# A change to a kernel

A Trainium2 kernel in Tile for eight cores. Each change is traced through the code before it is run; then its result is given, and at the end why.

## The inputs

From the reference program:

~~~python
kernel_name = 'mk_conv_preact_d2_conv_nhwc384_e50372'
~~~

The reference program's inputs, by name, type and shape, before any split over the cores:

~~~text
x: bfloat16 [16, 56, 56, 384]
L0_conv_w_h: bfloat16 [384, 384]
L0_conv_b_h: bfloat16 [384]
L0_conv_w_c: bfloat16 [384, 384]
L0_conv_b_c: bfloat16 [384]
L0_conv_w_r1: bfloat16 [384, 96]
L0_conv_b_r1: bfloat16 [96]
L0_conv_w_r2: bfloat16 [96, 1152]
L0_conv_b_r2: bfloat16 [1152]
L0_conv_w_p: bfloat16 [384, 384]
L0_conv_b_p: bfloat16 [384]
~~~

## The kernel

This version passes the check below.

~~~python
import numpy as np
import ml_dtypes
from concourse import bass, mybir
from concourse.libnrt import PhysicalAddress, logical_to_physical_core_id
from concourse.replica_groups import get_dma_mask_from_physical
BF = mybir.dt.bfloat16
F32 = mybir.dt.float32
ALU = mybir.AluOpType
ACTF = mybir.ActivationFunctionType
AX = mybir.AxisListType
G = [list(range(8))]
C = 384
HW = 3136
P = 112
NT = 28
T = 4
NG = NT // T
W0S = (0, 119, 247)
W1S = (138, 266, 384)
SLOTS = (
    [(0, 16 * k, 1, k) for k in range(3)]
    + [(0, 48 + 16 * k, 7, k) for k in range(3)]
    + [(0, 96 + 16 * k, 3, k) for k in range(2)]
    + [(1, 0, 3, 2)]
    + [(1, 16 + 16 * k, 5, k) for k in range(3)]
    + [(1, 64 + 16 * k, 0, k) for k in range(2)]
    + [(1, 96 + 16 * k, 4, k) for k in range(2)]
    + [(2, 0, 0, 2), (2, 32, 4, 2)]
)
SHIFT = (-2, -1, 0, 1, 2, 1, 0, -1)
EDGES = (
    (0, 0, 96, -1),
    (0, 96, 128, 1),
    (1, 0, 64, 1),
    (1, 64, 96, -2),
    (1, 96, 128, 2),
    (2, 0, 32, -2),
    (2, 32, 64, 2),
)
def input_shard_spec():
    return {"x": (("core_a", "core_b", "hbm"), None, None, None)}
def _bf(a):
    return np.ascontiguousarray(a).astype(ml_dtypes.bfloat16)
def _consts():
    b5 = np.zeros((P, 113), np.float32)
    for o in range(P):
        lo, hi = max(o % 56 - 2, 0), min(o % 56 + 2, 55)
        for i in range(lo, hi + 1):
            b5[o - o % 56 + i, o] = 60 // (hi - lo + 1)
    b5[:, 112] = 1.0
    ind = np.zeros((P, 3), np.float32)
    ind[:, 0] = 1.0
    ind[:56, 1] = 1.0
    ind[56:, 2] = 1.0
    ch = np.arange(C)
    gm = (ch[:, None] // 12 == ch[None, :] // 12).astype(np.float32)
    d = ch[:, None] - ch[None, :]
    c20 = ((d >= -10) & (d <= 9)).astype(np.float32)
    c20p = np.zeros((128, 3, 147), np.float32)
    for k in range(3):
        c20p[:, k, : W1S[k] - W0S[k]] = c20[128 * k : 128 * k + 128, W0S[k] : W1S[k]]
    perm = np.zeros((C, C), np.float32)
    for s, p0, res, k in SLOTS:
        for i in range(16):
            perm[8 * (16 * k + i) + res, 128 * s + p0 + i] = 1.0
    em = np.zeros((C, 5), np.float32)
    for c in range(C):
        s = SHIFT[c % 8]
        em[c, 4] = abs(s) / 56.0
        rows = {1: (3,), 2: (2, 3), -1: (0,), -2: (0, 1), 0: ()}[s]
        for r in rows:
            em[c, r] = 1.0 / HW
    def nat(a):
        return a.reshape(3, 128, -1).transpose(1, 0, 2)
    bfs = dict(b5=b5, ind=ind, gm=nat(gm), c20=c20p, perm=nat(perm), ident=np.eye(128, dtype=np.float32))
    return {k: _bf(v) for k, v in bfs.items()}, nat(em).astype(np.float32)
def low_bits(mask, n, rot=0):
    e = [i for i in range(16) if mask >> i & 1]
    e = [e[(rot + k) % len(e)] for k in range(n)]
    return sum(1 << i for i in e)
def kernel(tc, ins, outs):
    nc = tc.nc
    x, out = ins["x"], outs[0]
    V, A, PE = nc.vector, nc.scalar, nc.tensor
    pid = nc.sync.partition_id()
    S = 3
    E = 2
    NE = 8
    xd = x.rearrange("i h w c -> i (h w) c").rearrange("i (n p) c -> i p n c", p=P)
    ov = out.rearrange("i h w c -> (i h w) c").rearrange("(r i n p) c -> r i p n c", r=8, i=2, p=P)
    oa = out.rearrange("i h w c -> (i h w) c").rearrange("(r i n p) c -> i p r n c", r=8, i=2, p=P)
    cbf, emf = _consts()
    from contextlib import ExitStack
    with ExitStack() as es:
        cp = es.enter_context(tc.sbuf_pool(name="const", bufs=1))
        xp = es.enter_context(tc.sbuf_pool(name="xin", bufs=2))
        tp = es.enter_context(tc.sbuf_pool(name="xT", bufs=1))
        sp = es.enter_context(tc.sbuf_pool(name="S", bufs=1))
        yp = es.enter_context(tc.sbuf_pool(name="y", bufs=1))
        wp_ = es.enter_context(tc.sbuf_pool(name="work", bufs=2))
        sm = es.enter_context(tc.sbuf_pool(name="small", bufs=2))
        s1 = es.enter_context(tc.sbuf_pool(name="small1", bufs=1))
        rp = es.enter_context(tc.sbuf_pool(name="recv", bufs=1))
        pt = es.enter_context(tc.psum_pool(name="pt", bufs=2))
        pg = es.enter_context(tc.psum_pool(name="pg", bufs=1))
        pp = es.enter_context(tc.psum_pool(name="pp", bufs=2))
        pb = es.enter_context(tc.psum_pool(name="pb", bufs=1))
        pn = es.enter_context(tc.psum_pool(name="pn", bufs=1))
        xtiles = {}
        def load(i, g, eng):
            t = xp.tile([P, T, C], BF, name="xin")
            eng.dma_start(out=t[:], in_=xd[i][:, g * T : (g + 1) * T, :])
            xtiles[i, g] = t
        cst = {}
        for n in ("ident", "ind", "gm", "perm", "b5", "c20"):
            a = cbf[n]
            t = cp.tile(list(a.shape), BF, name=f"c_{n}")
            h = nc.inline_tensor(a, name=f"cd_{n}")
            nc.scalar.dma_start(out=t[:], in_=h[:])
            cst[n] = t
        em = cp.tile([128, 3, 5], F32, name="em")
        nc.scalar.dma_start(out=em[:], in_=nc.inline_tensor(emf, name="cd_em")[:])
        ident = cst["ident"]
        wt = {}
        for n, key in (("wh", "L0_conv_w_h"), ("wc", "L0_conv_w_c"), ("wp", "L0_conv_w_p")):
            t = cp.tile([128, 3, C], BF, name=n)
            nc.gpsimd.dma_start(out=t[:], in_=ins[key].rearrange("(k p) j -> p k j", p=128))
            wt[n] = t
        wr1 = cp.tile([128, 3, 96], BF, name="wr1")
        nc.gpsimd.dma_start(out=wr1[:], in_=ins["L0_conv_w_r1"].rearrange("(k p) j -> p k j", p=128))
        wr2 = cp.tile([96, 3 * C], BF, name="wr2")
        nc.gpsimd.dma_start(out=wr2[:], in_=ins["L0_conv_w_r2"][:, :])
        bias = {}
        for n, key in (("bh", "L0_conv_b_h"), ("bc", "L0_conv_b_c")):
            t = cp.tile([128, 3], BF, name=n)
            nc.gpsimd.dma_start(out=t[:], in_=ins[key].rearrange("(k p) -> p k", p=128))
            bias[n] = t
        br1 = cp.tile([96, 1], BF, name="br1")
        nc.gpsimd.dma_start(out=br1[:], in_=ins["L0_conv_b_r1"].rearrange("(p o) -> p o", o=1))
        br2 = cp.tile([128, 3, 3], BF, name="br2")
        nc.gpsimd.dma_start(out=br2[:], in_=ins["L0_conv_b_r2"].rearrange("(m p k) -> p m k", p=128, k=3))
        bp = cp.tile([1, C], BF, name="bp")
        nc.gpsimd.dma_start(out=bp[:], in_=ins["L0_conv_b_p"].rearrange("(o c) -> o c", o=1))
        br1f = cp.tile([96, 1], F32, name="br1f")
        V.tensor_copy(br1f[:], br1[:])
        ones = cp.tile([1, 128], BF, name="ones")
        V.memset(ones[:], 1.0)
        pbias = cp.tile([128, 3], F32, name="pbias")
        V.scalar_tensor_tensor(pbias[:], bias["bh"][:], 2.0, bias["bc"][:], op0=ALU.mult, op1=ALU.add)
        wcT = cp.tile([128, 3, C], BF, name="wcT")
        whT0 = cp.tile([128, 3, C], BF, name="whT0")
        whTs = cp.tile([128, 3, C], BF, name="whTs")
        V.memset(whT0[:], 0.0)
        V.memset(whTs[:], 0.0)
        def weight_prep():
            for kj in range(3):
                ps = pt.tile([128, C], BF, name="pt")
                for kc in range(3):
                    PE.transpose(ps[:, kc * 128 : kc * 128 + 128], wt["wc"][:, kc, kj * 128 : kj * 128 + 128], ident[:])
                A.copy(wcT[:, kj, :], ps[:])
                ps = pt.tile([128, C], BF, name="pt")
                for kc in range(3):
                    PE.transpose(ps[:, kc * 128 : kc * 128 + 128], wt["wh"][:, kc, kj * 128 : kj * 128 + 128], ident[:])
                pv = ps[:].rearrange("p (i e) -> p e i", e=8)
                w0 = whT0[:, kj, :].rearrange("p (i e) -> p e i", e=8)
                for e in (2, 6):
                    V.tensor_copy(w0[:, e, :], pv[:, e, :])
                for s, p0, res, k in SLOTS:
                    V.tensor_copy(whTs[:, kj, 128 * s + p0 : 128 * s + p0 + 16], pv[:, res, 16 * k : 16 * k + 16])
        def split(src, shape, name, n=2):
            hl = sm.tile(shape + [2], BF, name=name)
            lo = sm.tile(shape, F32, name=name + "l")
            idx = (slice(None),) * len(shape)
            V.tensor_copy(hl[idx + (0,)], src)
            V.tensor_tensor(lo[:], src, hl[idx + (0,)], op=ALU.subtract)
            V.tensor_copy(hl[idx + (1,)], lo[:])
            return hl
        Sx = [sp.tile([128, HW], BF, name=f"S{s}") for s in range(3)]
        V.memset(Sx[2][:], 0.0)
        V.memset(Sx[2][64:65, :], 1.0)
        V.memset(Sx[2][96:97, :], 1.0)
        xT = [tp.tile([128, 3, HW], BF, name="xT")] * 2
        y = [yp.tile([P, NT, C], BF, name=f"y{i}") for i in range(2)]
        q2 = [yp.tile([128, 3, NG, T * 113], BF, name="q")] * 2
        st = {}
        def stage_a(i):
            gram = pg.tile([128, 3, 133], F32, name="gram")
            for g in range(NG):
                load(i, g, nc.sync)
                xt = xtiles[i, g]
                for kt in range(3):
                    ps = pt.tile([128, T * P], BF, name="pt")
                    for t in range(T):
                        n = g * T + t
                        xb = xt[:, t, kt * 128 : kt * 128 + 128]
                        PE.transpose(ps[:, t * P : (t + 1) * P], xb, ident[:P, :P])
                        first = n == 0 and kt == 0
                        last = n == NT - 1
                        PE.matmul(gram[:, kt, 0:128], xb, xb, start=first, stop=last, skip_group_check=True)
                        PE.matmul(gram[:, kt, 128:129], xb, cst["ind"][:, 0:1], start=False, stop=last, skip_group_check=True)
                        if n == 0:
                            PE.matmul(gram[:, kt, 129:131], xb, cst["ind"][:, 1:3], start=False, stop=True, skip_group_check=True)
                        if last:
                            PE.matmul(gram[:, kt, 131:133], xb, cst["ind"][:, 1:3], start=False, stop=True, skip_group_check=True)
                    dst = xT[i][:, kt, g * T * P : (g + 1) * T * P]
                    if (g * 3 + kt) % 2:
                        V.tensor_copy(dst, ps[:])
                    else:
                        A.copy(dst, ps[:])
            for n, (s, p0, res, k) in enumerate(SLOTS):
                sh = SHIFT[res] * 56
                src = xT[i][res : 128 : 8, k, :]
                dst = Sx[s][p0 : p0 + 16, :]
                eng = nc.sync if n % 2 else nc.gpsimd
                if sh > 0:
                    eng.dma_start(out=dst[:, sh:], in_=src[:, : HW - sh])
                else:
                    eng.dma_start(out=dst[:, : HW + sh], in_=src[:, -sh:])
            cs = sm.tile([128, 3, 2], F32, name="cs")
            junk = s1.tile([128, 128], F32, name="junk")
            for kt in range(3):
                V.scalar_tensor_tensor(junk[:], gram[:, kt, 0:128], 1.0 / HW, ident[:], op0=ALU.mult, op1=ALU.mult, accum_out=cs[:, kt, 1:2])
            V.tensor_scalar(cs[:, :, 0:1], gram[:, :, 128:129], 1.0 / HW, None, op0=ALU.mult)
            ee = sm.tile([128, 3, 4], F32, name="ee")
            V.tensor_tensor(ee[:], gram[:, :, 129:133], em[:, :, 0:4], op=ALU.mult)
            es_ = sm.tile([128, 3], F32, name="es")
            V.tensor_reduce(es_[:], ee[:], axis=AX.X, op=ALU.add)
            csl = split(cs[:], [128, 3, 2], "csl")
            ps = pt.tile([128, 3, 4], F32, name="pt")
            for m in range(3):
                for k in range(3):
                    if abs(k - m) <= 1:
                        PE.matmul(ps[:, m, :], cst["gm"][:, k, m * 128 : m * 128 + 128], csl[:, k].rearrange("p a b -> p (a b)"),
                                  start=(m == 0 and k == 0), stop=True, skip_group_check=True)
            gs = sm.tile([128, 3, 2], F32, name="gs")
            V.tensor_reduce(gs[:], ps[:].rearrange("p m (a b) -> p m a b", a=2), axis=AX.X, op=ALU.add)
            V.tensor_scalar(gs[:], gs[:], 1.0 / 12, None, op0=ALU.mult)
            mrd = sm.tile([128, 3, 3], F32, name="mrd")
            V.tensor_copy(mrd[:, :, 0], gs[:, :, 0])
            var = sm.tile([128, 3], F32, name="var")
            V.tensor_tensor(var[:], gs[:, :, 0], gs[:, :, 0], op=ALU.mult)
            V.tensor_tensor(var[:], gs[:, :, 1], var[:], op=ALU.subtract)
            V.tensor_scalar(var[:], var[:], 0.0, 1e-5, op0=ALU.max, op1=ALU.add)
            A.activation(var[:], var[:], ACTF.Sqrt)
            V.reciprocal(mrd[:, :, 1], var[:])
            d = sm.tile([128, 3], F32, name="d")
            V.tensor_tensor(d[:], cs[:, :, 0], gs[:, :, 0], op=ALU.subtract)
            e2 = sm.tile([128, 3], F32, name="e2")
            V.tensor_tensor(e2[:], gs[:, :, 0], em[:, :, 4], op=ALU.mult)
            V.tensor_tensor(e2[:], es_[:], e2[:], op=ALU.subtract)
            V.tensor_tensor(mrd[:, :, 2], d[:], e2[:], op=ALU.subtract)
            u = sm.tile([128, 3, 2], BF, name="u")
            V.tensor_tensor(u[:, :, 0], mrd[:, :, 2], mrd[:, :, 1], op=ALU.mult)
            V.tensor_tensor(u[:, :, 1], d[:], mrd[:, :, 1], op=ALU.mult)
            pl = pt.tile([128, 3, 2], F32, name="pt")
            for m in range(3):
                for w, col in (("wh", 0), ("wc", 1)):
                    for k in range(3):
                        PE.matmul(pl[:, m, col : col + 1], wt[w][:, k, m * 128 : m * 128 + 128], u[:, k, col : col + 1],
                                  start=(m == 0 and k == 0 and col == 0), stop=(k == 2), skip_group_check=True)
            pls = sm.tile([128, 3, 2], F32, name="pls")
            V.tensor_copy(pls[:], pl[:])
            pool = sm.tile([128, 3], F32, name="pool")
            V.scalar_tensor_tensor(pool[:], pls[:, :, 0], 2.0, pls[:, :, 1], op0=ALU.mult, op1=ALU.add)
            poolb = sm.tile([128, 3], BF, name="poolb")
            V.tensor_tensor(poolb[:], pool[:], pbias[:], op=ALU.add)
            ps1 = pt.tile([96, 1], F32, name="pt")
            for k in range(3):
                PE.matmul(ps1[:], wr1[:, k, :], poolb[:, k : k + 1], start=(k == 0), stop=(k == 2))
            h1 = sm.tile([96, 1], BF, name="h1")
            A.activation(h1[:], ps1[:], ACTF.Gelu, bias=br1f[:])
            ps2 = pt.tile([128, 3, 3], F32, name="pt")
            w2v = wr2[:].rearrange("p (m c k) -> p m k c", m=3, k=3)
            for m in range(3):
                for k in range(3):
                    PE.matmul(ps2[:, m, k : k + 1], w2v[:, m, k, :], h1[:], start=(m == 0 and k == 0), stop=True, skip_group_check=True)
            lg = sm.tile([128, 3, 3], F32, name="lg")
            V.tensor_tensor(lg[:], ps2[:], br2[:], op=ALU.add)
            mx = sm.tile([128, 3], F32, name="mx")
            V.tensor_reduce(mx[:], lg[:], axis=AX.X, op=ALU.max)
            V.tensor_tensor(lg[:], lg[:], mx[:].unsqueeze(2).to_broadcast([128, 3, 3]), op=ALU.subtract)
            A.activation(lg[:], lg[:], ACTF.Exp)
            V.tensor_reduce(mx[:], lg[:], axis=AX.X, op=ALU.add)
            V.reciprocal(mx[:], mx[:])
            a2 = sm.tile([128, 3], F32, name="a2")
            V.tensor_tensor(a2[:], lg[:, :, 2], mx[:], op=ALU.mult)
            a01 = sm.tile([128, 3], F32, name="a01")
            V.tensor_tensor(a01[:], lg[:, :, 0], lg[:, :, 1], op=ALU.add)
            V.tensor_tensor(a01[:], a01[:], mx[:], op=ALU.mult)
            wa01 = s1.tile([128, 3, C], BF, name="wa01")
            wa2 = s1.tile([128, 3, C], BF, name="wa2")
            for k in range(3):
                V.tensor_scalar(wa01[:, k], wt["wp"][:, k], a01[:, k : k + 1], None, op0=ALU.mult)
                A.mul(wa2[:, k], wt["wp"][:, k], a2[:, k : k + 1])
            mrl = split(mrd[:, :, 0:2], [128, 3, 2], "mrl")
            ps3 = pt.tile([128, 3, 4], F32, name="pt")
            for m in range(3):
                for k in range(3):
                    PE.matmul(ps3[:, m, :], cst["perm"][:, k, m * 128 : m * 128 + 128], mrl[:, k].rearrange("p a b -> p (a b)"),
                              start=(m == 0 and k == 0), stop=(k == 2), skip_group_check=True)
            ms = sm.tile([128, 3, 2], F32, name="ms")
            V.tensor_reduce(ms[:], ps3[:].rearrange("p m (a b) -> p m a b", a=2), axis=AX.X, op=ALU.add)
            for s, p0, p1, sh in EDGES:
                n = abs(sh) * 56
                dst = Sx[s][p0:p1, 0:n] if sh > 0 else Sx[s][p0:p1, HW - n :]
                V.tensor_copy(dst, ms[p0:p1, s, 0:1].to_broadcast([p1 - p0, n]))
            Wx = sm.tile([128, 3, C], BF, name="Wx")
            Ws = sm.tile([128, 3, C], BF, name="Ws")
            for m in range(3):
                pw = pp.tile([128, C], F32, name="P")
                for k in range(3):
                    PE.matmul(pw[:], wcT[:, k, m * 128 : m * 128 + 128], wa2[:, k], start=(k == 0), stop=False)
                for k in range(3):
                    PE.matmul(pw[:], whT0[:, k, m * 128 : m * 128 + 128], wa01[:, k], start=False, stop=(k == 2))
                A.mul(Wx[:, m], pw[:], mrd[:, m, 1:2])
                V.tensor_tensor(Wx[:, m, m * 128 : m * 128 + 128], Wx[:, m, m * 128 : m * 128 + 128], ident[:], op=ALU.add)
                pw = pp.tile([128, C], F32, name="P")
                for k in range(3):
                    PE.matmul(pw[:], whTs[:, k, m * 128 : m * 128 + 128], wa01[:, k], start=(k == 0), stop=(k == 2))
                V.tensor_scalar(Ws[:, m], pw[:], ms[:, m, 1:2], None, op0=ALU.mult)
            nm = sm.tile([128, 3, 2], F32, name="nm")
            V.tensor_scalar(nm[:, :, 0], mrd[:, :, 0], -1.0, None, op0=ALU.mult)
            V.tensor_scalar(nm[:, :, 1], ms[:, :, 0], -1.0, None, op0=ALU.mult)
            nml = split(nm[:], [128, 3, 2], "nml")
            bv = sm.tile([128, 3, 2], F32, name="bv")
            t1 = sm.tile([128, 3], F32, name="t1")
            V.tensor_tensor(bv[:, :, 0], bias["bh"][:], a01[:], op=ALU.mult)
            V.tensor_tensor(t1[:], bias["bc"][:], a2[:], op=ALU.mult)
            V.tensor_tensor(bv[:, :, 0], bv[:, :, 0], t1[:], op=ALU.add)
            V.tensor_tensor(bv[:, :, 1], pls[:, :, 0], a01[:], op=ALU.mult)
            V.tensor_tensor(t1[:], pls[:, :, 1], a2[:], op=ALU.mult)
            V.tensor_tensor(bv[:, :, 1], bv[:, :, 1], t1[:], op=ALU.add)
            V.tensor_tensor(bv[:, :, 1], bv[:, :, 1], bv[:, :, 0], op=ALU.add)
            bvl = split(bv[:], [128, 3, 2], "bvl")
            pv_ = pt.tile([1, C], F32, name="pt")
            n = 0
            for k in range(3):
                for b in range(2):
                    PE.matmul(pv_[:], bvl[:, k, 1, b : b + 1], wt["wp"][:, k], start=(n == 0), stop=(n == 5))
                    n += 1
            vrow = s1.tile([1, C], F32, name="vrow")
            V.tensor_tensor(vrow[:], pv_[:], bp[:], op=ALU.add)
            gv = sm.tile([1, 32], F32, name="gv")
            V.tensor_reduce(gv[:], vrow[:].rearrange("p (g e) -> p g e", e=12), axis=AX.X, op=ALU.add)
            gvr = s1.tile([1, 32, 12], F32, name="gvr")
            V.tensor_scalar(gvr[:], gv[:].unsqueeze(2).to_broadcast([1, 32, 12]), 1.0 / 12, None, op0=ALU.mult)
            gvf = gvr[:].rearrange("p g e -> p (g e)")
            pr = pt.tile([1, C], F32, name="pt")
            n = 0
            for k in range(3):
                for b in range(2):
                    PE.matmul(pr[:], bvl[:, k, 0, b : b + 1], wt["wp"][:, k], start=(n == 0), stop=False)
                    PE.matmul(pr[:], nml[:, k, 0, b : b + 1], Wx[:, k], start=False, stop=False)
                    PE.matmul(pr[:], nml[:, k, 1, b : b + 1], Ws[:, k], start=False, stop=(n == 5))
                    n += 1
            brow = s1.tile([1, C], F32, name="brow")
            V.tensor_tensor(brow[:], pr[:], bp[:], op=ALU.add)
            V.tensor_tensor(brow[:], brow[:], gvf, op=ALU.subtract)
            bhi = s1.tile([1, C], BF, name="bhi")
            V.tensor_copy(bhi[:], brow[:])
            V.tensor_tensor(brow[:], brow[:], bhi[:], op=ALU.subtract)
            V.tensor_copy(Ws[64:65, 2, :], bhi[:])
            V.tensor_copy(Ws[96:97, 2, :], brow[:])
            gvh = s1.tile([1, 2, C], BF, name="gvh")
            V.tensor_copy(gvh[:, 0], gvf)
            V.tensor_tensor(gvr[:].rearrange("p g e -> p (g e)"), gvf, gvh[:, 0], op=ALU.subtract)
            V.tensor_copy(gvh[:, 1], gvf)
            mb_ = s1.tile([128, 3, 2, P], BF, name="mb_")
            for k in range(3):
                V.tensor_copy(mb_[:, k], nml[:, k, 0, :].unsqueeze(2).to_broadcast([128, 2, P]))
            pm = pt.tile([P, C], F32, name="pt")
            for b in range(2):
                PE.matmul(pm[:], ones[:, 0:P], gvh[:, b], start=(b == 0), stop=False, skip_group_check=True)
            pc = pp.tile([128, 3], F32, name="P")
            for m in range(3):
                for b in range(2):
                    PE.matmul(pc[:, m : m + 1], gvh[:, b, m * 128 : m * 128 + 128], ones[:, 0:1], start=(m == 0 and b == 0), stop=True, skip_group_check=True)
            pm2 = pp.tile([P, C], F32, name="P")
            for m in range(3):
                for b in range(2):
                    PE.matmul(pm2[:, m * 128 : m * 128 + 128], mb_[:, m, b], ident[:], start=(m == 0 and b == 0), stop=True, skip_group_check=True)
            m2b = sm.tile([P, C], F32, name="m2b")
            V.tensor_copy(m2b[:], pm[:])
            V.tensor_tensor(m2b[:], m2b[:], pm2[:], op=ALU.subtract)
            nm2 = sm.tile([128, 3], F32, name="nm2")
            V.tensor_tensor(nm2[:], nm[:, :, 0], pc[:], op=ALU.subtract)
            st[i] = dict(Wx=Wx, Ws=Ws, m2b=m2b, nm2=nm2)
        def stage_b(i, g):
            d = st[i]
            sq = wp_.tile([P, T, C], BF, name="sq")
            for t in range(T):
                n = g * T + t
                tok = slice(n * P, (n + 1) * P)
                ps = pp.tile([P, C], F32, name="P")
                for k in range(3):
                    PE.matmul(ps[:], xT[i][:, k, tok], d["Wx"][:, k], start=(k == 0), stop=False)
                PE.matmul(ps[:], Sx[0][:, tok], d["Ws"][:, 0], start=False, stop=False)
                PE.matmul(ps[:], Sx[1][:, tok], d["Ws"][:, 1], start=False, stop=False)
                PE.matmul(ps[:], Sx[2][0:97, tok], d["Ws"][0:97, 2], start=False, stop=True)
                A.activation(sq[:, t], ps[:], ACTF.Square)
                V.tensor_tensor(y[i][:, n], ps[:], d["m2b"][:], op=ALU.add)
            for k in range(3):
                pq = pb.tile([128, T, 113], F32, name="b5")
                for t in range(T):
                    PE.matmul(pq[:, t], sq[:, t, k * 128 : k * 128 + 128], cst["b5"][:], start=(t == 0), stop=True, skip_group_check=True)
                dst = q2[i][:, k, g, :]
                if k == 1:
                    V.tensor_scalar(dst, pq[:].rearrange("p t n -> p (t n)"), 1.0 / 60, None, op0=ALU.mult)
                else:
                    A.mul(dst, pq[:].rearrange("p t n -> p (t n)"), 1.0 / 60)
        def stage_v(i):
            d = st[i]
            ss = sm.tile([128, 3, 1], F32, name="ss")
            qv = q2[i][:].rearrange("p k g (t n) -> p k (g t) n", n=113)
            for k in range(3):
                V.tensor_reduce(ss[:, k], qv[:, k, :, 112], axis=AX.X, op=ALU.add)
            ssl = split(ss[:, :, 0], [128, 3], "ssl")
            ps = pt.tile([128, 3, 2], F32, name="pt")
            for m in range(3):
                for k in range(3):
                    if abs(k - m) <= 1:
                        PE.matmul(ps[:, m, :], cst["gm"][:, k, m * 128 : m * 128 + 128], ssl[:, k],
                                  start=(m == 0 and k == 0), stop=True, skip_group_check=True)
            v2 = sm.tile([128, 3], F32, name="v2")
            V.tensor_reduce(v2[:], ps[:], axis=AX.X, op=ALU.add)
            V.tensor_scalar(v2[:], v2[:], 60.0 / (12 * HW), 1e-5, op0=ALU.mult, op1=ALU.add)
            V.reciprocal(v2[:], v2[:])
            c2 = sm.tile([128, 3, 147], BF, name="c2")
            for k in range(3):
                V.tensor_scalar(c2[:, k], cst["c20"][:, k], v2[:, k : k + 1], None, op0=ALU.mult)
            d["c2"] = c2
        def stage_c(i, g):
            d = st[i]
            s2 = wp_.tile([128, 3, T * P], BF, name="s2")
            for k in range(3):
                pq = pb.tile([128, T, P], F32, name="b5")
                for t in range(T):
                    PE.matmul(pq[:, t], y[i][:, g * T + t, k * 128 : k * 128 + 128], cst["b5"][:, 0:P], start=(t == 0), stop=True, skip_group_check=True)
                A.activation(s2[:, k], pq[:].rearrange("p t n -> p (t n)"), ACTF.Square, bias=d["nm2"][:, k : k + 1], scale=1.0 / 60)
            rt_ = wp_.tile([P, T, C], BF, name="ratio")
            for t in range(T):
                nd = []
                for w in range(2):
                    ps = pn.tile([P, C], F32, name=f"nd{w}")
                    for k in range(3):
                        if w == 0:
                            lhs = s2[:, k, t * P : (t + 1) * P]
                        else:
                            lhs = q2[i][:, k, g, t * 113 : t * 113 + P]
                        PE.matmul(ps[:, W0S[k] : W1S[k]], lhs, d["c2"][:, k, 0 : W1S[k] - W0S[k]], start=(k == 0), stop=(k == 2), skip_group_check=True)
                    nd.append(ps)
                den = s1.tile([P, C], F32, name="den")
                V.reciprocal(den[:], nd[1][:])
                V.scalar_tensor_tensor(rt_[:, t], nd[0][:], 1e-36, den[:], op0=ALU.max, op1=ALU.mult)
            V.tensor_scalar(rt_[:], rt_[:], 1.0, None, op0=ALU.min)
            yt = y[i][:, g * T : (g + 1) * T]
            nc.gpsimd.tensor_tensor(yt, rt_[:], yt, op=ALU.add)
        rts = [rp.tile([P, 7, E * C], BF, name=f"rt{j}") for j in range(S)]
        def exchange(cc, k):
            data, cred = cc.sems[:S], cc.sems[S:]
            j = k % S
            i, g = divmod(k, NT // E)
            rt = rts[j]
            mine = y[i][:, g * E : (g + 1) * E, :]
            for arm in tc.SwitchCoreId([mybir.EngineType.Pool], n=128):
                r = arm.logical % 8
                base = arm.logical - r
                PA = [PhysicalAddress.from_phys(logical_to_physical_core_id(base + q, arm.node_id_4, trn_type="TRN2")) for q in range(8)]
                if r:
                    if k >= S:
                        cc.wait_inc(cred[j], 1, acquire_for_writing=[rt[:, r - 1]], block_collective=True)
                    m = get_dma_mask_from_physical(arm.pa.phys, PA[0].phys)
                    cc.remote_dma(rt[:, r - 1], mine.rearrange("p t c -> p (t c)"), remote_sem=data[j], pid=PA[0].pnc,
                                  routing_id=PA[0].rid, dma_engine_mask=low_bits(m, NE))
                else:
                    if k == 0:
                        cc.wait_entry_barrier(synchronizes=[rt[:]])
                    if k >= S:
                        for q in range(1, 8):
                            m = get_dma_mask_from_physical(arm.pa.phys, PA[q].phys)
                            cc.remote_sem_update(cred[j], pid=PA[q].pnc, routing_id=PA[q].rid,
                                                 dma_engine_mask=low_bits(m, 1, q), release=[rt[:]])
                    cc.wait_inc(data[j], 7 * NE, acquire=[rt[:]])
            with tc.If(pid == 0):
                for e in range(E):
                    nc.sync.dma_start(out=oa[i][:, 1:, g * E + e, :], in_=rt[:, :, e * C : (e + 1) * C])
                nc.sync.dma_start(out=ov[0][i][:, g * E : (g + 1) * E, :], in_=mine)
        weight_prep()
        stage_a(0)
        for g in range(NG):
            stage_b(0, g)
        stage_v(0)
        with tc.collective(replica_groups=G, shared_outs=[t[:] for t in rts], sems=2 * S) as cc:
            for i in range(2):
                for g in range(NG):
                    if i:
                        stage_c(1, g)
                    else:
                        stage_c(0, g)
                    for e in range(T // E):
                        exchange(cc, (i * NG + g) * (T // E) + e)
                    if i == 0 and g == 0:
                        stage_a(1)
                if i == 0:
                    for g in range(NG):
                        stage_b(1, g)
                    stage_v(1)
~~~

## The check

Each version is built for the chip and then run in the instruction-level simulator with its race detector on. The run must end, and the outputs must be finite and agree with the reference within bounds. A version can fail by a data race, a semaphore race, a deadlock, NaN or inf, wrong values, a read of memory that it has not written, or a refusal by the build. The simulator fills memory that was never written with NaN and refuses most reads of bytes that still belong to an earlier tile. Tile gives a tile its slot at its first write; tiles of one tag take their slots in the order in which the code first writes them, while other ready work may be reordered; a deadlock over slots is found when the kernel is built. The race detector takes semaphore waits and drains, with what follows from them, as order. Queue order serves between TensorE's matmuls and transposes, except in the row-tile case below; on another engine it does not order a compute instruction's write after an earlier compute instruction's read, whatever the distance. It also counts as data races, when nothing orders them, two engines on one PSUM bank and 32-partition quadrant, reads included; two matmuls from different row tiles of one tiling mode into one bank and quadrant; and two Pool instructions in which different Q7 cores both read or both write the same 16 partitions, the cores being counted from each operand's start partition. A wait on an engine's compute instruction covers its earlier compute instructions. Most reads of SBUF or PSUM bytes last written under another tensor's name are refused, padding included.

## Change 1, to the kernel above

~~~diff
--- before.py
+++ after.py
@@ -145,13 +145,16 @@
         V.tensor_copy(br1f[:], br1[:])
         ones = cp.tile([1, 128], BF, name="ones")
         V.memset(ones[:], 1.0)
+        tiny = cp.tile([128, 1], F32, name="tiny")
+        V.memset(tiny[:], 1e-30)
+        neg1 = cp.tile([P, 1], F32, name="neg1")
+        nc.gpsimd.memset(neg1[:], -1.0)
         pbias = cp.tile([128, 3], F32, name="pbias")
         V.scalar_tensor_tensor(pbias[:], bias["bh"][:], 2.0, bias["bc"][:], op0=ALU.mult, op1=ALU.add)
         wcT = cp.tile([128, 3, C], BF, name="wcT")
         whT0 = cp.tile([128, 3, C], BF, name="whT0")
         whTs = cp.tile([128, 3, C], BF, name="whTs")
-        V.memset(whT0[:], 0.0)
-        V.memset(whTs[:], 0.0)
+        nc.gpsimd.memset(whTs[:], 0.0)
         def weight_prep():
             for kj in range(3):
                 ps = pt.tile([128, C], BF, name="pt")
@@ -161,12 +164,12 @@
                 ps = pt.tile([128, C], BF, name="pt")
                 for kc in range(3):
                     PE.transpose(ps[:, kc * 128 : kc * 128 + 128], wt["wh"][:, kc, kj * 128 : kj * 128 + 128], ident[:])
-                pv = ps[:].rearrange("p (i e) -> p e i", e=8)
-                w0 = whT0[:, kj, :].rearrange("p (i e) -> p e i", e=8)
-                for e in (2, 6):
-                    V.tensor_copy(w0[:, e, :], pv[:, e, :])
-                for s, p0, res, k in SLOTS:
-                    V.tensor_copy(whTs[:, kj, 128 * s + p0 : 128 * s + p0 + 16], pv[:, res, 16 * k : 16 * k + 16])
+                A.copy(whT0[:, kj, :], ps[:])
+            pv = whT0[:].rearrange("p j (i e) -> p j e i", e=8)
+            for s, p0, res, k in SLOTS:
+                nc.gpsimd.tensor_copy(whTs[:, :, 128 * s + p0 : 128 * s + p0 + 16], pv[:, :, res, 16 * k : 16 * k + 16])
+            for e in (0, 1, 3, 4, 5, 7):
+                nc.gpsimd.memset(pv[:, :, e, :], 0.0)
         def split(src, shape, name, n=2):
             hl = sm.tile(shape + [2], BF, name=name)
             lo = sm.tile(shape, F32, name=name + "l")
@@ -176,9 +179,9 @@
             V.tensor_copy(hl[idx + (1,)], lo[:])
             return hl
         Sx = [sp.tile([128, HW], BF, name=f"S{s}") for s in range(3)]
-        V.memset(Sx[2][:], 0.0)
-        V.memset(Sx[2][64:65, :], 1.0)
-        V.memset(Sx[2][96:97, :], 1.0)
+        nc.gpsimd.memset(Sx[2][:], 0.0)
+        nc.gpsimd.memset(Sx[2][64:65, :], 1.0)
+        nc.gpsimd.memset(Sx[2][96:97, :], 1.0)
         xT = [tp.tile([128, 3, HW], BF, name="xT")] * 2
         y = [yp.tile([P, NT, C], BF, name=f"y{i}") for i in range(2)]
         q2 = [yp.tile([128, 3, NG, T * 113], BF, name="q")] * 2
@@ -437,7 +440,6 @@
                 for t in range(T):
                     PE.matmul(pq[:, t], y[i][:, g * T + t, k * 128 : k * 128 + 128], cst["b5"][:, 0:P], start=(t == 0), stop=True, skip_group_check=True)
                 A.activation(s2[:, k], pq[:].rearrange("p t n -> p (t n)"), ACTF.Square, bias=d["nm2"][:, k : k + 1], scale=1.0 / 60)
-            rt_ = wp_.tile([P, T, C], BF, name="ratio")
             for t in range(T):
                 nd = []
                 for w in range(2):
@@ -449,12 +451,13 @@
                             lhs = q2[i][:, k, g, t * 113 : t * 113 + P]
                         PE.matmul(ps[:, W0S[k] : W1S[k]], lhs, d["c2"][:, k, 0 : W1S[k] - W0S[k]], start=(k == 0), stop=(k == 2), skip_group_check=True)
                     nd.append(ps)
-                den = s1.tile([P, C], F32, name="den")
-                V.reciprocal(den[:], nd[1][:])
-                V.scalar_tensor_tensor(rt_[:, t], nd[0][:], 1e-36, den[:], op0=ALU.max, op1=ALU.mult)
-            V.tensor_scalar(rt_[:], rt_[:], 1.0, None, op0=ALU.min)
-            yt = y[i][:, g * T : (g + 1) * T]
-            nc.gpsimd.tensor_tensor(yt, rt_[:], yt, op=ALU.add)
+                den = wp_.tile([P, C], F32, name="den")
+                A.activation(den[:], nd[1][:], ACTF.Identity, bias=tiny[0:P, :])
+                nc.gpsimd.tensor_tensor(den[:], den[:], neg1[:].to_broadcast([P, C]), op=ALU.pow)
+                ra = wp_.tile([P, C], BF, name="ratio")
+                V.scalar_tensor_tensor(ra[:], nd[0][:], 1e-30, den[:], op0=ALU.add, op1=ALU.mult)
+                yt = y[i][:, g * T + t]
+                V.tensor_tensor(yt, ra[:], yt, op=ALU.add)
         rts = [rp.tile([P, 7, E * C], BF, name=f"rt{j}") for j in range(S)]
         def exchange(cc, k):
             data, cred = cc.sems[:S], cc.sems[S:]
~~~

### Trace

1. Hunks in order.
 - `tiny` [128,1] and `neg1` [P,1], both F32, join pool `const`; Vector fills the first, Pool the second.
 - `whTs` is zeroed by Pool. The `whT0` memset goes.
 - `weight_prep`: one `A.copy` per kj fills `whT0[:, kj, :]`. Afterwards 16 Pool copies gather into `whTs`, and 6 Pool memsets clear six residues of `whT0`.
 - The three memsets of `Sx[2]` (all, 64:65, 96:97) move from Vector to Pool.
 - `stage_c`: the [P,T,C] `ratio` tile and the clamp go. `den` moves from `s1` to `wp_`. ScalarE reads `nd1`, Pool does `pow`, Vector does the product and the add into `y`.

2. Constants. `tiny[:]` is written whole before `tiny[0:P, :]` is read, and `neg1[:]` likewise. Both are 4-byte SBUF writes, and both names are new in a bufs=1 pool. This closes on the two memset lines.

3. Is `whT0` fully written before use? For kj=0, 1, 2 the `A.copy(whT0[:, kj, :], ps[:])` writes all 384 columns. The view `p j (i e) -> p j e i` is [128,3,8,48]. A copy with slot (0,16,1,1) reads `pv[:, :, 1, 16:32]`, which is [128,3,16], and writes `whTs[:, :, 16:32]`, also [128,3,16]. The last slot (2,32,4,2) reads rows 32:48 and writes columns 288:304. Shapes agree.
   The cleared residues are 0,1,3,4,5,7, leaving 2 and 6, the ones whose `SHIFT` is 0. The old code filled exactly those two over zeros, so the content is unchanged. Unused columns of `whTs` keep the zero from its memset.

4. Order inside that block. The clears overwrite bytes the copies read, on the same engine. These are accesses of one tracked tile, a write after a read, and Tile records such pairs and generates the semaphores. Copies and clears all start at partition 0, so core k serves 16k..16k+15 in each. No cross-core overlap arises among them.

5. `Sx[2]` on Pool. `Sx[2][:]` starts at partition 0, so core 4 writes partitions 64..79 and core 6 writes 96..111. For `Sx[2][64:65, :]`, counting cores from the operand's start partition gives core 0 the partitions from 64. The 96:97 memset likewise gives core 0 the partitions from 96. The Trainium skill's GPSIMD page states that consecutive Pool instructions are not a barrier between cores: a core starts its share of N+1 while others may still write N.
   Is whole-then-64 ordered? The two overlap in bytes, a write after a write that Tile tracks; the wait that follows would cover the whole-tile memset and every Pool compute instruction before it. The same holds for whole-then-96. The 64 and 96 memsets use core 0 for both and touch different partitions.

6. What comes next on Pool after the 96:97 memset? `weight_prep()` is called later, so the next compute is `nc.gpsimd.tensor_copy(whTs[:, :, 0:16], ...)` on 128 partitions. Core 4 writes 64..79 and core 6 writes 96..111, the blocks core 0 was writing for `Sx[2]`. The check counts two Pool instructions as a race when different cores both write the same 16 partitions. As with its rule for PSUM banks, that text names partitions and not bytes.
   Does a wait stand between? The copy needs `whT0` from ScalarE, whose chain runs back through TensorE to the `wh` load and `ident`. It also needs the `whTs` memset, which is earlier on Pool than the `Sx[2]` memsets. Neither leads back to the 64:65 or 96:97 memset. `Sx[2]` and `whTs` are different tiles, so no tracked data dependency joins them. The old code had these three memsets on Vector, and its only Pool compute was an add starting at partition 0. Whether the builder adds an edge for Q7 cores is not printed.

7. `stage_c` legality. ScalarE reads PSUM `nd1` and writes SBUF F32 with a [112,1] F32 bias. Pool's `pow` has only SBUF operands: `den` and a stride-0 broadcast of `neg1`. The Trainium skill does not say which operators Pool's tensor_tensor takes, and nothing printed forbids this one. Vector's `scalar_tensor_tensor` has one PSUM input, `nd[0]`, and SBUF `den`. `nd0` and `nd1` are separate tags, each in its own bank, so ScalarE and Vector do not meet there.

8. Values. Both products sum nonnegative squares with nonnegative weights. With `nd1`=0 the new form gives 1e30 × 1e-30 = 1; the old gave inf, clamped to 1. The numerator is the square of a window mean and the denominator a mean of squares, with weights 20, 15 or 12 over 60, so the ratio exceeds 1 only by rounding. Losing the clamp costs about a bf16 rounding.

9. Slots and space. `den` goes from 1×1536 to 2×1536 bytes; `ratio` from 2×3072 to 2×768. The total shrinks. At t=2 `den` reuses t=0's slot after Vector's read, with no cycle.

10. Could Pool deadlock? `pow` sits in Pool's stream with the exchange waits, where the old add also sat. Core 0 sends credits at k before its data wait, and the senders need them only from k=3. No new cycle. `mine` is now written by Vector and still named in `remote_dma`, so the dependency is visible.

11. Weighing. Arithmetic, shapes, slots and deadlock close. The riskiest place is the pair from step 6: the one-partition memsets at 64 and 96 against the first full-height Pool copy into `whTs`, with different cores on the same partition blocks and no wait found in the printed lines. If the check goes by partitions and the builder adds no edge for Q7 cores, this is a data race on every schedule that keeps the written order; if it goes by bytes, Tile's tracking closes step 5 and the version passes. The forecast leans to the race, with real doubt.

Verdict before the run: it fails with a data race (chance of passing: 45 in 100).

### Result

The version passed the check.

## Why change 1 passed

A near version was refused by the build:

~~~text
AssertionError: tensor_tensor on nc.gpsimd: divide with in0 dt.float32, in1 dt.float32 and out dt.bfloat16 has no Pool-engine datapath: with a floating-point out the Pool engine runs only pow, or add, subtract and mult on floating-point inputs (neuron-cc: NCC_IBIR766 "the Pool engine only supports pow/add/subtract/mult for float TensorTensor", or NCC_IXCG966 / NCC_IXCG083 when in0 is a 32- or 64-bit integer); use nc.vector.tensor_tensor
~~~

From that version to this one:

~~~diff
--- before.py
+++ after.py
@@ -148,4 +148,6 @@
         tiny = cp.tile([128, 1], F32, name="tiny")
         V.memset(tiny[:], 1e-30)
+        neg1 = cp.tile([P, 1], F32, name="neg1")
+        nc.gpsimd.memset(neg1[:], -1.0)
         pbias = cp.tile([128, 3], F32, name="pbias")
         V.scalar_tensor_tensor(pbias[:], bias["bh"][:], 2.0, bias["bc"][:], op0=ALU.mult, op1=ALU.add)
@@ -450,10 +452,9 @@
                         PE.matmul(ps[:, W0S[k] : W1S[k]], lhs, d["c2"][:, k, 0 : W1S[k] - W0S[k]], start=(k == 0), stop=(k == 2), skip_group_check=True)
                     nd.append(ps)
-                num = wp_.tile([P, C], F32, name="num")
                 den = wp_.tile([P, C], F32, name="den")
-                V.tensor_scalar(num[:], nd[0][:], 1e-30, None, op0=ALU.add)
                 A.activation(den[:], nd[1][:], ACTF.Identity, bias=tiny[0:P, :])
+                nc.gpsimd.tensor_tensor(den[:], den[:], neg1[:].to_broadcast([P, C]), op=ALU.pow)
                 ra = wp_.tile([P, C], BF, name="ratio")
-                nc.gpsimd.tensor_tensor(ra[:], num[:], den[:], op=ALU.divide)
+                V.scalar_tensor_tensor(ra[:], nd[0][:], 1e-30, den[:], op0=ALU.add, op1=ALU.mult)
                 yt = y[i][:, g * T + t]
                 V.tensor_tensor(yt, ra[:], yt, op=ALU.add)
~~~

The place where it could most easily have broken is the new Pool arithmetic in `stage_c`. The near version formed the ratio with `nc.gpsimd.tensor_tensor(ra[:], num[:], den[:], op=ALU.divide)`, and the build refused it. The deciding rule comes from the message: with a floating-point output, Pool's tensor_tensor runs only `pow`, or add, subtract and mult on floating-point inputs.

This version keeps Pool inside that list with `op=ALU.pow`, taking `den` to the power -1 through `neg1`. It moves the product to `V.scalar_tensor_tensor(ra[:], nd[0][:], 1e-30, den[:], op0=ALU.add, op1=ALU.mult)`. Pool sees only SBUF: ScalarE first brings `nd[1]` out of PSUM. `den` and `neg1` both start at partition 0 in every Pool access, so each core meets only its own partitions. Adding 1e-30 keeps the reciprocal of a zero sum finite, at 1e30.

The `Sx[2]` memsets move to Pool with starts 0, 64 and 96, so different cores do write the same blocks there. Those overlaps lie within one tile, which Tile tracks, generating the semaphores. The first copy into `whTs` follows, but its bytes belong to another tile. The run reported no race there. A chip run: not run.

The trace in hindsight. The lean drawn from step 6 went wrong. Step 6 set `nc.gpsimd.memset(Sx[2][96:97, :], 1.0)` against the copies into `whTs`, and step 11 leaned on no wait being found between them, though step 6 left open whether the builder adds an edge for Q7 cores. `Sx[2]` comes from pool `S` and `whTs` from pool `const`, both live throughout, so no byte is shared. The printed check names only partitions for this rule, so it is the passing run that speaks for an order between the two. Step 1 also miscounted: `SLOTS` has 18 entries, so `weight_prep` makes 18 Pool copies and not 16, which changes nothing in the argument. The overlap that does share bytes, whole tile against rows 64 and 96, was closed correctly in step 5.

Step 7 left `pow` open as not forbidden. The message now settles it as allowed, and shows `divide` is not.

Step 10 spoke of exchange waits in Pool's stream as if all ran there. `cc.wait_inc(data[j], ...)` only declares a count and itself holds no engine; it delays the later accesses to `rt`. Of the two `wait_inc` calls, only the credit one, with `block_collective=True`, runs as a Pool wait. The conclusion of no new cycle still stands.

To carry over. When elementwise work moves to Pool, check the operator against the engine's float list before its timing. When a Pool operand starts off partition 0, look for a cross-core hazard where different cores both read or both write the same 16 partitions, and for what orders the two instructions.
